# A change to a kernel

A Trainium2 kernel in raw Bass. Each change is traced through the code before it is run; then its result is given, and at the end why.

## The inputs

From the reference program:

~~~python
kernel_name = 'mk_seq_postln_d1_jaxref_r4_c45933'
_drawn_inputs = setup_inputs
def setup_inputs(seed: int=0):
    np.random.seed(seed)
    _w = jnp.asarray
    def _L0_attn_setup():
        import jax, jax.numpy as jnp
        import numpy as np
        K_FACTOR = 0.5
        key = jax.random.key(seed)
        k1, k2, k3, k4 = jax.random.split(key, 4)
        B, S, H, I = (1, 512, 1024, 2752)
        x = jax.random.normal(k1, (B, S, H), dtype=jnp.float32)
        w_gate = jax.random.normal(k2, (I, H), dtype=jnp.float32) * 0.02
        w_up = jax.random.normal(k3, (I, H), dtype=jnp.float32) * 0.02
        w_down = jax.random.normal(k4, (H, I), dtype=jnp.float32) * 0.02
        return {'x': x, 'w_gate': w_gate, 'w_up': w_up, 'w_down': w_down}
    _L0_attn_in = _L0_attn_setup()
    def _L0_ffn_setup():
        import jax, jax.numpy as jnp
        import numpy as np
        LORA_SCALING = 1.0 / 2.0
        def _qlora_linear(x, wq, A, B):
            w = jnp.tile(wq, (1, 4))
            base = x @ w.T
            lora = x @ A.T @ B.T
            return base + lora * LORA_SCALING
        key = jax.random.key(seed)
        ks = jax.random.split(key, 10)
        d, h, r = (1024, 2752, 2)
        return {'x': jax.random.normal(ks[0], (16, 1, d), dtype=jnp.float32), 'w1q': jax.random.normal(ks[1], (h, d // 4), dtype=jnp.float32) * 0.02, 'a1': jax.random.normal(ks[2], (r, d), dtype=jnp.float32) * 0.02, 'b1': jax.random.normal(ks[3], (h, r), dtype=jnp.float32) * 0.02, 'w3q': jax.random.normal(ks[4], (h, d // 4), dtype=jnp.float32) * 0.02, 'a3': jax.random.normal(ks[5], (r, d), dtype=jnp.float32) * 0.02, 'b3': jax.random.normal(ks[6], (h, r), dtype=jnp.float32) * 0.02, 'w2q': jax.random.normal(ks[7], (d, h // 4), dtype=jnp.float32) * 0.02, 'a2': jax.random.normal(ks[8], (r, h), dtype=jnp.float32) * 0.02, 'b2': jax.random.normal(ks[9], (d, r), dtype=jnp.float32) * 0.02}
    _L0_ffn_in = _L0_ffn_setup()
    _d = {'L0_attn_x': _L0_attn_in['x'], 'L0_attn_w_gate': _L0_attn_in['w_gate'], 'L0_attn_w_up': _L0_attn_in['w_up'], 'L0_attn_w_down': _L0_attn_in['w_down'], 'L0_ffn_w1q': _L0_ffn_in['w1q'], 'L0_ffn_a1': _L0_ffn_in['a1'], 'L0_ffn_b1': _L0_ffn_in['b1'], 'L0_ffn_w3q': _L0_ffn_in['w3q'], 'L0_ffn_a3': _L0_ffn_in['a3'], 'L0_ffn_b3': _L0_ffn_in['b3'], 'L0_ffn_w2q': _L0_ffn_in['w2q'], 'L0_ffn_a2': _L0_ffn_in['a2'], 'L0_ffn_b2': _L0_ffn_in['b2']}
    _x0 = _d['L0_attn_x']
    _d['L0_attn_x'] = jax.random.normal(jax.random.fold_in(jax.random.key(seed), 1), (2, 1024, 1024), dtype=_x0.dtype)
    del _x0
    return _d
def setup_inputs(seed=0):
    import zlib
    import numpy as np
    out = dict(_drawn_inputs(seed))
    spreads = {}
    factors = {'L0_ffn_a1': 8.0,
     'L0_ffn_b1': 8.0,
     'L0_ffn_a3': 8.0,
     'L0_ffn_b3': 8.0,
     'L0_ffn_a2': 8.0,
     'L0_ffn_b2': 8.0}
    for name, (base, spread) in spreads.items():
        noise = np.random.default_rng([zlib.crc32(name.encode()), seed]).standard_normal(out[name].shape)
        drawn = base * np.exp(spread * noise) if base else spread * noise
        out[name] = jnp.asarray(drawn.astype(out[name].dtype))
    for name, factor in factors.items():
        out[name] = (out[name] * factor).astype(out[name].dtype)
    return out
~~~

## The kernel

This version passes the check below. Parts that the changes do not touch are left out, as marked.

~~~python
from contextlib import ExitStack
import concourse.bass as bass
from concourse import mybir
F32 = mybir.dt.float32
F32R = mybir.dt.float32r
I8 = mybir.dt.int8
I32 = mybir.dt.int32
ALU = mybir.AluOpType
ACT = mybir.ActivationFunctionType
AX = mybir.AxisListType
P = 128
TOK, H, I = 2048, 1024, 2752
TB = 512
NB = TOK // TB
NT = TB // P
# ... lines 16 to 20 left out
assert sum(WIDTHS) == I
# ... lines 22 to 35 left out
YC = NC - Y_ROWS
J_Y = next(j for j in range(NJ) if SETS[j][-1] >= YC)
J_ORDER = list(range(J_Y, NJ)) + list(range(J_Y - 1, -1, -1))
# ... lines 39 to 46 stand in the diff
IQ = I // Q4
CQ = -(-IQ // P)
LASTQ = IQ - (CQ - 1) * P
PAIR = 2 * LASTQ
R = 2
LORA = 0.5
STEPS = (CQ - 1) * Q4 + Q4 // 2
IB = (CQ - 1) * Q4 * P + Q4 // 2 * PAIR
T2 = PAIR
LR = T2 + R
assert T2 % 32 == 0 and LR <= P
NW2 = 2 * CQ
UP = 32
QUAD = (0, UP, 2 * UP, 3 * UP)
LX = QUAD[-1] + 3 * R
PAIRS = STEPS // 2
# ... lines 63 to 71 stand in the diff
    twos = {2: (0, 1), 3: (2, 3)}
    ones = {2: (0,), 3: (1,), 4: (2,), 5: (3,)}
    return [(j, k, (twos if b == 0 or j == NJ - 1 else ones).get(k, ())) for j, k in at if 0 <= k < GROUPS + 2]
# ... lines 75 to 100 left out
class Steps:
# ... lines 102 to 115 left out
    def end(self, per, count):
        assert self.n == per, (self.n, per)
        base, n = self.outer.pop()
# ... lines 119 to 125 stand in the diff
            return ctx.enter_context(nc.semaphore(name))
        room = 212600
        arena = ctx.enter_context(nc.sbuf_tensor("arena", [P, room], I8))
        start = nc.sbuf_base - room if nc.sbuf_base >= room else 0
        at = {"next": start}
        def sb(name, shape, dt, size, offset=None):
            n = size
            for d in shape[1:]:
                n *= d
            o = at["next"] if offset is None else offset
            if offset is None:
                at["next"] = -(-(o + n) // 32) * 32
                assert at["next"] <= start + room, (name, at["next"] - start)
            at[name] = o
            return nc.alloc_sbuf_tensor_at(name, shape, dt, offset=o)
# ... lines 141 to 154 left out
        junkd = sb("junkd", [P, I], I8, 1)
        junka = sb("junka", [P, I // 2], I8, 1)
        ident = sb("ident", [P, P], F32, 4)
# ... lines 158 to 178 left out
        mv = sb("mv", [P, NT, 2], F32, 4)
        ve = sb("ve", [P, NT], F32, 4)
# ... lines 181 to 187 stand in the diff
        assert at["scr"] + 5 * H <= at["mags"]
        over = {"at": at["v"]}
        def put(name, shape, dt):
            n = 4
            for d in shape[1:]:
                n *= d
            o = over["at"]
            over["at"] = -(-(o + n) // 32) * 32
            return sb(name, shape, dt, 4, offset=o)
        w2h = put("w2h", [P, CQ, H], F32R)
        b13 = put("b13", [P, IB], F32R)
        a13s = put("a13s", [P, KH, LX], F32)
        a2raw = put("a2raw", [P, STEPS, R], F32)
        split_b = put("split_b", [P, 2], F32)
        split_x = put("split_x", [P, 2], F32)
        rep = put("rep", [P, 2, NT, P], F32)
        assert over["at"] <= at["hTh"]
        over["at"] = at["xTh"]
        w2l = put("w2l", [P, CQ, H], F32R)
        w2_in_place = sb("w2_in_place", [P, CQ, H], F32, 4, offset=at["w2l"])
        xa = put("xa", [P, 2, H], F32)
        assert over["at"] <= at["wh"]
        over["at"] = at["hTh"]
        xsh = put("xsh", [P, 2, KQ, TB], F32R)
        xsl = put("xsl", [P, 2, KQ, TB], F32R)
        lx = put("lx", [P, 2, TB], F32R)
        acc = put("acc", [P, 2, R, TB], F32)
        assert over["at"] <= at["y"]
        over["at"] = at["hTl"]
        hq0h = put("hq0h", [P, CQ, TB], F32R)
        hq0l = put("hq0l", [P, CQ, TB], F32R)
        hq1h = put("hq1h", [P, CQ, TB], F32R)
        w13l = put("w13l", [P, 2, 2, 512], F32R)
        assert over["at"] <= at["xTh"]
        over["at"] = at["wh"]
        hq1l = put("hq1l", [P, CQ, TB], F32R)
        w13h = put("w13h", [P, 2, 2, 512], F32R)
        assert over["at"] <= at["sgn"]
        hqh, hql = (hq0h, hq1h), (hq0l, hq1l)
        fold = (sb("fold0", [P, CQ, TB], F32, 4, offset=at["hq0l"]), sb("fold1", [P, CQ, TB], F32, 4, offset=at["hq1l"]))
        w13_in_place = sb("w13_in_place", [P, 2, 2, 512], F32, 4, offset=at["w13l"])
        ya = (sb("ya0", [P, 2, H], F32, 4, offset=at["w13l"]), sb("ya1", [P, 2, H], F32, 4, offset=at["w13h"]))
# ... lines 230 to 236 stand in the diff
        over["at"] = at["sgn"]
        braw = put("braw", [P, IB], F32)
        assert over["at"] <= at["ident"]
        over["at"] = at["scr"]
        rest = put("rest", [P, TB], F32)
        sel = put("sel", [P, R, LR], F32)
        assert over["at"] <= at["mags"]
        halves = sb("halves", [P, KH // 2, P], F32, 4, offset=at["rest"])
        def down_done(name, h):
            c = (at[name] - at[h]) // (TB * 4)
            assert c <= YC
# ... lines 248 to 250 left out
        psum = ctx.enter_context(nc.psum_tensor("banks", [P, 8, 512], F32))
        banks = [psum[:, i, :] for i in range(8)]
# ... lines 253 to 265 left out
        d_done, d_evac = sem("d_done"), sem("d_evac")
        probe, signs = sem("probe"), sem("signs")
        flag_ready = sem("flag_ready")
        x_in, ve_ready, rstd_ready, nb_ready, norm_done, x1_out = (
            sem("x_in"), sem("ve_ready"), sem("rstd_ready"), sem("nb_ready"), sem("norm_done"), sem("x1_out"))
        xa_in = [sem(f"xa_in{i}") for i in range(2)]
        small_in, b_zero, b_in, b_ready, sel_ready = (
            sem("small_in"), sem("b_zero"), sem("b_in"), sem("b_ready"), sem("sel_ready"))
        l_fold = sem("l_fold")
        w13_hi, w13_lo, w13_used = sem("w13_hi"), sem("w13_lo"), sem("w13_used")
        x1t_done, x1t_ready, t1_done, l_ready = sem("x1t_done"), sem("x1t_ready"), sem("t1_done"), sem("l_ready")
        gg_done, uu_done, s_done, h_done, f_done = (
            sem("gg_done"), sem("uu_done"), sem("s_done"), sem("h_done"), sem("f_done"))
        xs_ready = sem("xs_ready")
        a_in, tok_done, xf_out, xf_in = sem("a_in"), sem("tok_done"), sem("xf_out"), sem("xf_in")
        xt_in = [sem(f"xt_in{i}") for i in range(2)]
        rep_ready, xf_turned, xs0_hi, xs0_ready = sem("rep_ready"), sem("xf_turned"), sem("xs0_hi"), sem("xs0_ready")
# ... lines 283 to 286 left out
        passed_dve, passed_pool, passed_pe, passed_sp = (
            sem("passed_dve"), sem("passed_pool"), sem("passed_pe"), sem("passed_sp"))
# ... lines 289 to 309 left out
        def _(sp):
            def load(n, src, cols):
                if n >= RING:
                    sp.wait_ge(pe_used, n - RING + 1)
                sp.sem_inc(passed_sp, 1)
                sp.dma_start(w_in_place[:, ring(n, cols)], src).then_inc(raw_in[n % RING], 16)
            def load_gu(w, base, i):
                load(base + i, w[i, :, 0:width(i // KH)], width(i // KH))
            def load_x(b, k):
                if b:
                    sp.wait_ge(pe_used, gate_at(b) - KH + k + 1)
                sp.sem_inc(passed_sp, 1)
                sp.dma_start(x_in_place[:, k, :], xT[b, :, k * TB:(k + 1) * TB]).then_inc(x_raw[k], 16)
            def send_squares(b, n):
                for j, k, back in sent_at(b, n):
                    o, m = SETS[j][0] * TB, len(SETS[j]) * P
                    bounce = turning[b, j, :, 0:GROUPS * m]
                    if k == 0:
                        sp.wait_ge(squares_done, NT * (NJ * b + j + 1))
                        sp.sem_inc(passed_sp, 1)
                        sp.dma_start(bounce, squares[:, o:o + GROUPS * m]).then_inc(t_out, 16)
                    if back:
                        sp.wait_ge(t_out, 16 * (NJ * b + j + 1))
                        sp.sem_inc(passed_sp, 1)
# ... lines 334 to 337 left out
            def load_a_row(b, c):
                sp.wait_ge(squares_done, NT * NJ * b)
                sp.sem_inc(passed_sp, 1)
                sp.dma_start(v[:, c, I - H:I], arow[:, c, :]).then_inc(a_in, 16)
            def load_tokens(b, t):
                n = NT * b + t
                sp.wait_ge(x1_out, 16 * NT * (b + 1))
                if n >= 2:
                    sp.sem_inc(passed_sp, 1)
                    sp.wait_ge(xf_out, 16 * (n - 1))
                sp.sem_inc(passed_sp, 1)
                sp.dma_start(xt[n % 2][:, :], x1[b, :, t, :]).then_inc(xt_in[n % 2], 16)
            def store_folded(b, t):
                n = NT * b + t
# ... lines 352 to 369 stand in the diff
                        send_squares(b - 1, NG + i)
                    if b == 0 and i < KH // 2:
# ... lines 372 to 385 left out
            def x_tiles(b):
                sp.wait_ge(pe_used, down_at(b) + Y_USED)
                sp.sem_inc(passed_sp, 1)
# ... lines 389 to 406 left out
            def load_b(g, half):
                sp.wait_ge(b_zero, 1)
                for i, src in ((0, b1), (1, b3)):
                    r0 = UP * (2 * half + i) + R * g
# ... lines 411 to 428 stand in the diff
                    sp.wait_ge(w13_used, n - 1)
                else:
                    sp.wait_ge(pe_used, LAST_D + Y_USED)
                if h and p < 2:
                    sp.sem_inc(passed_sp, 1)
                    sp.wait_ge(out_done, 16 * NT * (2 * h - 1))
                for w in range(2):
                    sp.sem_inc(passed_sp, 1)
                    sp.dma_start(w13_in_place[:, n % 2, w, :], w13[p, w, :, :]).then_inc(w13_in[n % 2][w], 16)
            def load_y(b):
                if b % 2 == 0:
                    sp.wait_ge(w13_used, PAIRS * (b // 2 + 1))
                    sp.sem_inc(passed_sp, 1)
                    for i in range(2):
                        sp.dma_start(ya[i][:, :, :], x1[b, :, 2 * i:2 * i + 2, :]).then_inc(y_in[0], 16)
                else:
                    if b == 1:
                        sp.wait_ge(x1_out, 16 * NT * NB)
                    else:
                        sp.wait_ge(out_done, 16 * NT * (b - 1))
                    sp.sem_inc(passed_sp, 1)
                    sp.dma_start(y[:, :, :], x1[b, :, :, :]).then_inc(y_in[1], 16)
# ... lines 451 to 456 stand in the diff
                    load_w2((d - 5) // 2)
                if 12 <= d < 18:
# ... lines 459 to 466 stand in the diff
                load_13(0, p)
# ... lines 468 to 482 stand in the diff
        @block.gpsimd
        def _(pool):
            nc.gpsimd.memset(ident[:], 0.0).then_inc(pool_s, 1)
            pool.wait_ge(pool_s, 1)
            nc.gpsimd.affine_select(out=ident[:], in_=ident[:], compare_op=ALU.not_equal, fill=1.0, base=0,
# ... lines 488 to 492 left out
            def less(hi, lo, landed, done):
                nc.gpsimd.tensor_tensor(lo, landed, hi.bitcast(F32), ALU.subtract).then_inc(done, 1)
# ... lines 495 to 523 left out
            def inv_std(n, whole=slice(0, NT)):
                pool.wait_ge(ve_ready, n + 1)
                nc.gpsimd.tensor_tensor(rstd[:, whole], ve[:, whole], mhalf[:, whole], ALU.pow).then_inc(rstd_ready, 1)
# ... lines 527 to 532 left out
            for b in range(1, NB):
# ... lines 534 to 536 left out
                for i in range(NG):
                    low_gu(up_at(b), i)
                    if i == KH - 1:
                        inv_std(b - 1)
# ... lines 541 to 547 left out
            def low_13(h, p):
                n = PAIRS * h + p
# ... lines 550 to 552 left out
            def low_q(h, c, bb):
                rows = rows_of(c)
                pool.wait_ge(qh_done, FOLDS * h + 2 * c + bb + 1)
                nc.gpsimd.tensor_tensor(hql[bb][0:rows, c, :], fold[bb][0:rows, c, :], hqh[bb][0:rows, c, :].bitcast(F32),
                                        ALU.subtract).then_inc(ql_done, 1)
            def pairs(h):
# ... lines 559 to 566 stand in the diff
                        low_q(h, p // 2, 0)
# ... lines 568 to 573 stand in the diff
            pairs(1)
            inv_std(NB + 2)
            inv_std(2 * NB - 1, FRONT)
            inv_std(2 * NB, BACK)
        @block.scalar
        def _(act):
            st = Steps(act, act_s)
            def high(landed, count, hi, piece):
                act.wait_ge(landed, count)
                nc.scalar.copy(hi, piece).then_inc(hi_done, 1)
# ... lines 584 to 589 left out
            def high_x(b, k):
                act.wait_ge(x_raw[k], 16 * b + 16)
                nc.scalar.copy(xTh[:, k, :], x_in_place[:, k, :]).then_inc(x_hi, 1)
            def evac(b, j):
                if b >= 2 and j == J_A:
                    act.wait_ge(tok_done, NT * (b - 1))
                for t in range(NT):
# ... lines 597 to 603 left out
                    nc.scalar.activation(dst, banks[2 * t + j % 2][:, 0:width(j)], ACT.Silu).then_inc(g_freed, 1)
# ... lines 605 to 629 left out
            def turned(b, n):
                for j, g in cast_at(b, n):
                    if g == 0:
                        act.wait_ge(t_in[j % 2], 16 * GROUPS * (NJ // 2 * b + j // 2 + 1))
                    nc.scalar.copy(h_part(hTh, j, g), h_part(landed, j, g)).then_inc(t_hi, 1)
# ... lines 635 to 641 left out
            def norm(b):
                act.wait_ge(nb_ready, b + 1)
# ... lines 644 to 653 left out
            def norm_x1(b, t):
                norm_tile(t, y[:, t, :])
                send_tile(b, t, y[:, t, :], x1[b, :, t, :], x1_out)
            def norm_out(b, t):
                norm_tile(t, y_tile(b, t))
                send_tile(NB + b, t, y_tile(b, t), out[b, :, t, :], out_done)
            def copy_u(j):
                for t in range(NT):
# ... lines 662 to 665 left out
                    nc.scalar.copy(w0[:, in_chunk(j, t)], banks[2 * t + j % 2][:, 0:width(j)]).then_inc(u0_copied, 1)
# ... lines 667 to 707 left out
                down_then_up(b)
            for d in range(ND):
# ... lines 710 to 715 stand in the diff
                    e = d - (ND - NW2 - 2)
                    c, sl, rows = e // 2, slice((e % 2) * 512, (e % 2 + 1) * 512), rows2_of(e // 2)
                    act.wait_ge(w2_raw[e], 16)
                    nc.scalar.copy(w2h[0:rows, c, sl], w2_in_place[0:rows, c, sl]).then_inc(w2_hi, 1)
            def high_13(h, p):
                n = PAIRS * h + p
                for w in range(2):
                    act.wait_ge(w13_in[n % 2][w], 16 * (n // 2 + 1))
                    if n == 0 and w == 0:
                        act.wait_ge(pe_used, USED2)
# ... lines 726 to 732 stand in the diff
                    act.wait_ge(t1_done, i - 1)
                    act.wait_ge(l_fold, i - 1)
                for n in range(2):
                    nc.scalar.copy(x1T[:, i % 2, 4 * n:4 * n + 4, :].rearrange("p k t -> p (k t)"), banks[5 + n])\
                        .then_inc(x1t_ready, 1)
            def high_q(h, c, bb):
                rows = rows_of(c)
                act.wait_ge(f_done, FOLDS * h + 2 * c + bb + 1)
                nc.scalar.copy(hqh[bb][0:rows, c, :], fold[bb][0:rows, c, :]).then_inc(qh_done, 1)
            def pairs(h):
                for p in range(PAIRS):
                    if p < PAIRS - 1:
                        high_13(h, p + 1)
                    rows = rows_of(p // 2)
                    for bb in range(2):
                        s = number(h, p, bb)
                        if p == bb == 0:
# ... lines 750 to 756 stand in the diff
                        nc.scalar.activation(sg[0:rows, :, :], psum[0:rows, 4 * (s % 2):4 * (s % 2) + 2, :], ACT.Silu)\
                            .then_inc(s_done, 1)
                        if bb == 1 and ends(p):
# ... lines 760 to 778 stand in the diff
                        norm_out(b - 1, 2 * t)
                        norm_out(b - 1, 2 * t + 1)
# ... lines 781 to 783 left out
            for b in range(2):
                for k in range(KQ):
                    high_xf(b, k)
# ... lines 787 to 792 left out
            for n, tiles in ((2 * NB - 1, range(NT - 1)), (2 * NB, (NT - 1,))):
                act.wait_ge(nb_ready, n + 1)
                for t in tiles:
                    norm_out(NB - 1, t)
        @block.vector
        def _(dve):
# ... lines 799 to 822 left out
            def tokens(b, t):
                n = NT * b + t
                x = xt[n % 2]
                if t == 0:
                    dve.wait_ge(a_in, 16 * 2 * R * (b + 1))
                dve.wait_ge(xt_in[n % 2], 16 * (n // 2 + 1))
                for w in range(2):
                    for r in range(R):
                        st.done()
                        step(V.scalar_tensor_tensor(out=junkx[:, :], in0=x[:, :], scalar=1.0, in1=v[:, R * w + r, I - H:I],
                                                    op0=ALU.mult, op1=ALU.mult, accum_out=dots[:, b, t, w, r:r + 1]))
                st.done()
                step(V.tensor_tensor(x[:, 0:H // 2], x[:, 0:H // 2], x[:, H // 2:H], ALU.add))
                st.done()
                V.tensor_tensor(x[:, 0:HQ], x[:, 0:HQ], x[:, HQ:2 * HQ], ALU.add).then_inc(tok_done, 1)
# ... lines 838 to 971 left out
            def take_down(b1, n):
                dve.wait_ge(x_in, 16 * (b1 + 1))
                for t in range(NT):
# ... lines 975 to 979 left out
                    V.tensor_tensor(s, banks[2 * t + n][:, :], s, ALU.add).then_inc(d_evac, 1)
                dve.wait_ge(d_evac, 8 * b1 + 4 * (n + 1))
            def norm_sums(n, tile, tiles=range(NT), whole=slice(0, NT)):
                for t in tiles:
                    for i in range(2):
                        step(V.bn_stats(stats[:, t, i, :], tile(t)[:, i * 512:(i + 1) * 512]))
                    st.done_apart(passed_dve)
                    step(V.bn_aggr(mv[:, t, :], stats[:, t, :, :].rearrange("p n s -> p (n s)")))
                if tiles[-1] == whole.stop - 1:
                    st.done()
                    if n:
                        dve.wait_ge(norm_done, NT * min(n, 2 * NB - 1))
                        dve.sem_inc(passed_dve, 1)
                    V.tensor_scalar(ve[:, whole], mv[:, whole, 1], EPS, None, ALU.add).then_inc(ve_ready, 1)
            def norm_bias(n, whole=slice(0, NT)):
                dve.wait_ge(rstd_ready, n + 1)
                V.scalar_tensor_tensor(out=nbias[:, whole], in0=mv[:, whole, 0], scalar=-1.0, in1=rstd[:, whole], op0=ALU.mult,
                                       op1=ALU.mult).then_inc(nb_ready, 1)
# ... lines 998 to 1005 left out
            def take_up(b):
                masked(b, 0)
                for j in range(NJ):
                    for t in range(NT):
# ... lines 1010 to 1015 left out
                        V.tensor_tensor(s, banks[2 * t + j % 2][:, 0:width(j)], s, ALU.mult).then_inc(u_freed, 1)
# ... lines 1017 to 1023 left out
            def turn(b, j):
# ... lines 1025 to 1029 left out
                for t in range(NT):
                    dve.wait_ge(u_freed, 8 + 4 * NJ * b + 4 * j + t + 1)
                    src = w0[:, in_chunk(j, t)] if b == 0 else v[:, t, cols(j)]
# ... lines 1033 to 1043 left out
            def turned(b, j):
                for g in range(NT):
                    dve.wait_ge(t_hi, NT * (NJ * b + j) + g + 1)
                    V.tensor_tensor(h_part(hTl, j, g), h_part(landed, j, g), h_part(hTh, j, g).bitcast(F32),
                                    ALU.subtract).then_inc(t_lo, 1)
# ... lines 1049 to 1054 left out
            for k in range(KH):
                dve.wait_ge(x_hi, k + 1)
                V.tensor_tensor(xTl[:, k, :], x_in_place[:, k, :], xTh[:, k, :].bitcast(F32), ALU.subtract).then_inc(x_lo, 1)
# ... lines 1058 to 1073 left out
            for b in range(1, NB):
                if b > 1:
                    for j in range(NJ):
# ... lines 1077 to 1079 left out
                        if j < 2:
                            for t in (2 * j, 2 * j + 1):
                                tokens(b - 2, t)
                    dve.wait_ge(xf_out, 16 * NT * (b - 1))
                search(b)
                norm_sums(b - 1, lambda t: y[:, t, :])
                take_up(b)
            def fill(part, value):
                step(V.memset(part, value))
# ... lines 1089 to 1109 stand in the diff
            st.done()
# ... lines 1111 to 1124 stand in the diff
                if i:
                    dve.wait_ge(xs_ready, i)
                st.done()
                V.tensor_tensor(halves[:], x1T[:, i % 2, 0:KH // 2, :], x1T[:, i % 2, KH // 2:KH, :], ALU.add).then_inc(l_fold, 1)
                dve.wait_ge(l_fold, i + 1)
                step(V.tensor_tensor(xf[:], halves[:, 0:KQ, :], halves[:, KQ:2 * KQ, :], ALU.add))
                st.done()
                tt = slice(t * P, (t + 1) * P)
                step(V.tensor_copy(xsh[:, b % 2, :, tt], xf[:]))
# ... lines 1134 to 1143 stand in the diff
                step(V.tensor_scalar(rest[0:LX, :], bank[0:LX, :], split_x[0:LX, 0:1], None, ALU.mult))
                st.done()
                step(V.scalar_tensor_tensor(out=x, in0=x.bitcast(F32), scalar=split_x[0:LX, 1:2],
                                            in1=rest[0:LX, :], op0=ALU.mult, op1=ALU.add))
                st.done()
                dve.sem_inc(l_ready, 1)
            def pair(h, p, bb):
# ... lines 1151 to 1154 left out
                V.tensor_tensor(h2[0:rows, :, :], psum[0:rows, 4 * (s % 2) + 2:4 * (s % 2) + 4, :], sg[0:rows, :, :], ALU.mult)\
                    .then_inc(h_done, 1)
                dve.wait_ge(h_done, s + 1)
# ... lines 1158 to 1168 left out
                for i in range(2):
                    for r in range(R):
                        w, part = a2raw[0:rows, 2 * p + i, r:r + 1], acc[0:rows, bb, r, :]
# ... lines 1172 to 1182 left out
            def low_rank_h(b):
# ... lines 1184 to 1188 left out
                step(V.tensor_copy(hi, banks[4][T2:LR, :]))
                st.done()
                V.tensor_tensor(lo, banks[4][T2:LR, :], hi.bitcast(F32), ALU.subtract).then_inc(t2_ready, 1)
            def take_out(b, t):
                if t == 0:
                    dve.wait_ge(y_in[b % 2], (32, 16)[b % 2] * (b // 2 + 1))
                for n in range(2):
                    dve.wait_ge(e_done, 2 * NT * b + 2 * t + n + 1)
                    s = y_tile(b, t)[:, n * 512:(n + 1) * 512]
                    V.tensor_tensor(s, banks[2 * (t % 2) + n][:, :], s, ALU.add).then_inc(e_evac, 1)
            def pairs(h):
                for p in range(PAIRS):
                    for bb in range(2):
# ... lines 1202 to 1218 stand in the diff
                    if last and t == NT - 2:
                        norm_bias(n, FRONT)
                norm_bias(NB + b + last, BACK if last else slice(0, NT))
            for b in range(2):
                for k in range(KQ):
# ... lines 1224 to 1230 stand in the diff
                second(2 * h + 1)
        @block.tensor
        def _(pe):
# ... lines 1234 to 1238 left out
            def chunk(b, base, j, done, first_waits, takes_x=False):
                for i in range(KH):
# ... lines 1241 to 1245 left out
                    for t in range(NT):
# ... lines 1247 to 1249 left out
                        ins = three(banks[2 * t + j % 2][:, 0:width(j)], xTh[:, i, tt], xTl[:, i, tt], wh[:, w],
# ... lines 1251 to 1254 left out
            def silu_taken(b, n):
                pe.wait_ge(g_freed, 4 * NJ * (b + 1) + n)
                pe.sem_inc(passed_pe, 1)
            def copied(n):
                pe.wait_ge(u0_copied, n)
            def taken_up(b, n):
                pe.wait_ge(u_freed, 8 + 4 * NJ * b + n)
                pe.sem_inc(passed_pe, 1)
# ... lines 1263 to 1281 left out
            def up(b):
                def waits(j, t):
                    if j < 2:
                        pe.wait_ge(d_evac, 8 * (b - 1) + 4 * j + t + 1)
                        pe.sem_inc(passed_pe, 1)
# ... lines 1287 to 1289 left out
            def down(b, bank_waits):
                for d in range(ND):
# ... lines 1292 to 1294 left out
                    if n == 0 and j is not None:
                        pe.wait_ge(t_lo, NT * (NJ * b + j + 1))
                        pe.sem_inc(passed_pe, 1)
                    w = ring(down_at(b) + d)
                    for t in range(NT):
# ... lines 1300 to 1302 left out
                        dst, first, last = banks[2 * t + n][:, :], d < 2, d >= ND - 2
# ... lines 1304 to 1311 left out
            for i in range(24):
                nc.tensor.transpose(banks[7][:, 0:P], ident[:, :], ident[:, :])
# ... lines 1314 to 1320 left out
                down(b - 1, lambda t, n: silu_taken(b, 4 * n + t + 1))
                up(b)
# ... lines 1323 to 1354 stand in the diff
                                           start=k == 0, stop=k == KH - 1)
                ins.then_inc(t1_done, 1)
            def pair(h, p, bb):
                s, c, rows, n = number(h, p, bb), p // 2, rows_of(p // 2), PAIRS * h + p
                if p == 0 and h == 0:
                    pe.wait_ge(xs0_ready, KQ * (bb + 1))
                    if bb == 0:
                        pe.wait_ge(d_evac, 8 * NB)
                    else:
# ... lines 1364 to 1375 stand in the diff
                xh, xl = xsh[:, bb, :, :], xsl[:, bb, :, :]
                for w in range(2):
                    if bb == 0:
                        pe.wait_ge(w13_lo, 2 * n + w + 1)
                        pe.sem_inc(passed_pe, 1)
                    if p:
                        pe.wait_ge((s_done, h_done)[w], s - 1)
                        pe.sem_inc(passed_pe, 1)
                    for i in range(2):
                        if h and p == bb == 0:
                            pe.wait_ge(e_evac, 4 * NT - 3 + 2 * w + i)
                            pe.sem_inc(passed_pe, 1)
                        if h and p == 0 and bb == w == i == 1:
                            pe.wait_ge(l_ready, 4)
                            pe.sem_inc(passed_pe, 1)
                        if h == p == bb == i == 0 and w == 1:
                            pe.wait_ge(xs0_ready, 2 * KQ)
                            pe.sem_inc(passed_pe, 1)
                        dst = banks[4 * (s % 2) + 2 * w + i][0:rows, :]
# ... lines 1395 to 1400 left out
                if h == p == bb == 0:
                    pe.wait_ge(l_ready, 1)
                    pe.sem_inc(passed_pe, 1)
                for i in range(2):
                    mm = slice((2 * p + i) * P, (2 * p + i) * P + rows) if p < PAIRS - 1 else \
                        slice(2 * p * P + i * rows, 2 * p * P + (i + 1) * rows)
                    for w, done in enumerate((gg_done, uu_done)):
                        p0 = QUAD[2 * i + w]
                        nc.tensor.matmul(banks[4 * (s % 2) + 2 * w + i][0:rows, :], b13[p0:p0 + 3 * R, mm],
                                         lx[p0:p0 + 3 * R, bb, :], start=False, stop=True).then_inc(done, 1)
            def low_rank_h(b):
                pe.wait_ge(acc_ready, b + 1)
                pe.sem_inc(passed_pe, 1)
                if b % 2 == 0:
                    pe.wait_ge(s_done, number(b // 2, PAIRS - 1, 1) + 1)
                else:
                    pe.wait_ge(t2_ready, b)
                pe.sem_inc(passed_pe, 1)
                for r in range(R):
                    ins = nc.tensor.matmul(banks[4][0:LR, :], sel[:, r, :], acc[:, b % 2, r, :], start=r == 0, stop=r == R - 1)
                ins.then_inc(t2_done, 1)
            def down_2(b):
                h, bb = b // 2, b % 2
                def bank_waits(t):
                    if bb == 0 and t < 2:
                        pe.wait_ge(h_done, number(h, PAIRS - 1, 0) + 1)
                    else:
                        pe.wait_ge(e_evac, 2 * (NT * b + t - 1))
                    pe.sem_inc(passed_pe, 1)
                def product(t, n, c):
                    rows, w, tt = rows2_of(c), slice(n * 512, (n + 1) * 512), slice(t * P, (t + 1) * P)
                    ins = three(banks[2 * (t % 2) + n][:, :], hqh[bb][0:rows, c, tt], hql[bb][0:rows, c, tt], w2h[0:rows, c, w],
                                w2l[0:rows, c, w], c == 0, c == CQ - 1)
                    if c == CQ - 1:
                        ins.then_inc(e_done, 1)
                def all_but_last(t, n):
# ... lines 1437 to 1447 stand in the diff
                all_but_last(0, 0)
                all_but_last(0, 1)
# ... lines 1450 to 1455 left out
                pe.sem_inc(passed_pe, 1)
# ... lines 1457 to 1464 left out
                for t in range(2, NT):
# ... lines 1466 to 1468 left out
                    turn_next(t)
                    all_but_last(t, 1)
# ... lines 1471 to 1477 stand in the diff
            pe.wait_ge(w2_lo, NW2)
            for h in range(2):
                for p in range(PAIRS):
# ... lines 1481 to 1526 left out
    for at in (0, LASTQ):
# ... lines 1528 to 1546 left out
~~~

## The check

Each version is built for the chip and then run in the instruction-level simulator with its race detector on. The run must end, and the outputs must be finite and agree with the reference within bounds. A version can fail by a data race, a semaphore race, a deadlock, NaN or inf, wrong values, a read of memory that it has not written, or a refusal by the build. The simulator fills memory that was never written with NaN and refuses most reads of bytes that still belong to an earlier tile.

## Change 1, to the kernel above

~~~diff
--- before.py
+++ after.py
@@ -39,8 +39,8 @@
 D_ORDER = [c for j in J_ORDER for c in SETS[j][::-1]]
 Y_USED = 2 * (NC - SETS[J_Y][0])
 assert TAIL == P // 2 and sorted(D_ORDER) == list(range(NC))
-XF_BANKS = ((4, 6, 5), (2, 3, 7))
-FOLDED = [(0, 0), (0, 1), (1, 0), (1, 1), (0, 2), (1, 2)]
+XF_BANKS = ((4, 6, 5), (2, 3, 7), (5, 6, 7))
+FOLDED = [(0, 0), (0, 1), (1, 0), (1, 1), (0, 2), (1, 2), (2, 0), (2, 1), (2, 2)]
 Q4 = 4
 HQ = H // Q4
 KQ = HQ // P
@@ -63,9 +63,9 @@
 FOLDS = 2 * CQ
 SENT_0 = (16, 20, 24, 32, 36, 43)
 CAST_0 = (21, 25, 29, 37, 41, 47)
-A_AT = (8, 11, 12, 13)
-TOKENS_AT = (14, 15, 21, 24)
-STORE_AT = (19, 22, 30, 31)
+A_AT, A_LAST = (8, 11, 12, 13), (6, 8, 10, 12)
+TOKENS_AT, TOKENS_LAST = (14, 15, 21, 24), (13, 14, 21, 23)
+STORE_AT, STORE_LAST = (19, 22, 30, 31), (18, 20, 27, 28)
 def sent_at(b, n):
     first = SENT_0 if b == 0 else [KH * (j + 2) - 1 for j in range(NJ)]
     at = [(j, n - f) for j, f in enumerate(first)]
@@ -119,7 +119,7 @@
         self.base, self.n = base, n + per * count
 def program(nc, xT, xtok, wg, wu, wd, w13, w2, a13, arow, a2, b1, b3, out):
     x1 = nc.dram_tensor("x1", (NB, P, NT, H), F32, kind="Internal").ap()
-    folded = nc.dram_tensor("folded", (2, P, NT * HQ), F32, kind="Internal").ap()
+    folded = nc.dram_tensor("folded", (3, P, NT * HQ), F32, kind="Internal").ap()
     turning = nc.dram_tensor("turning", (NB, NJ, P, NT * CW), F32, kind="Internal").ap()
     with ExitStack() as ctx:
         def sem(name):
@@ -181,7 +181,7 @@
         mhalf = sb("mhalf", [P, NT], F32, 4)
         rstd = sb("rstd", [P, NT], F32, 4)
         nbias = sb("nbias", [P, NT], F32, 4)
-        dots = sb("dots", [P, 2, NT, 2, R], F32, 4)
+        dots = sb("dots", [P, NB - 1, NT, 2, R], F32, 4)
         xt = (sb("xt0", [P, H], F32, 4, offset=at["scr"]), sb("xt1", [P, H], F32, 4, offset=at["junkd"]))
         assert at["junkd"] + 4 * H <= at["ident"]
         junkx = sb("junkx", [P, H], I8, 1, offset=at["scr"] + 4 * H)
@@ -230,7 +230,8 @@
         over["at"] = at["sgn"]
         x1T = put("x1T", [P, 2, KH, P], F32)
         xf = put("xf", [P, KQ, P], F32)
-        assert over["at"] <= at["junkd"]
+        rep2 = put("rep2", [P, NT, P], F32)
+        assert over["at"] <= at["ident"]
         over["at"] = at["sgn"]
         sg = put("sg", [P, 2, TB], F32)
         h2 = put("h2", [P, 2, TB], F32)
@@ -352,18 +353,18 @@
                 sp.wait_ge(tok_done, n + 1)
                 sp.sem_inc(passed_sp, 1)
                 sp.dma_start(folded[b, :, t * HQ:(t + 1) * HQ], xt[n % 2][:, 0:HQ]).then_inc(xf_out, 16)
-            def tokens_at(b, i):
-                if i in A_AT:
-                    load_a_row(b, A_AT.index(i))
-                if i in STORE_AT:
-                    store_folded(b - 2, STORE_AT.index(i))
-                if i in TOKENS_AT:
-                    load_tokens(b - 2, TOKENS_AT.index(i))
+            def tokens_at(b, i, a_at, store_at, load_at):
+                if i in a_at:
+                    load_a_row(b, a_at.index(i))
+                if i in store_at:
+                    store_folded(b - 2, store_at.index(i))
+                if i in load_at:
+                    load_tokens(b - 2, load_at.index(i))
             def load_gate(b):
                 for i in range(NG):
                     load_gu(wg, gate_at(b), i)
                     if b >= 2:
-                        tokens_at(b, i)
+                        tokens_at(b, i, A_AT, STORE_AT, TOKENS_AT)
                     if b == 1:
                         send_squares(0, i)
                     if b >= 2:
@@ -411,18 +412,20 @@
                     sp.dma_start(braw[r0:r0 + R, :], src).then_inc(b_in, 16)
             def load_xa(b, t):
                 sp.wait_ge(x1_out, 16 * NT * (b + 1))
-                i = NT * (b - 2) + t
                 sp.sem_inc(passed_sp, 1)
-                if i < 2:
-                    sp.wait_ge(xf_turned, 6)
+                if t < 2:
+                    sp.wait_ge(xf_turned, (6, 9)[t])
                 else:
-                    sp.wait_ge(x1t_done, i - 1)
+                    sp.wait_ge(x1t_done, t - 1)
                 sp.sem_inc(passed_sp, 1)
-                sp.dma_start(xa[:, i % 2, :], x1[b, :, t, :]).then_inc(xa_in[i % 2], 16)
+                sp.dma_start(xa[:, (t + 1) % 2, :], x1[b, :, t, :]).then_inc(xa_in[t % 2], 16)
             def load_xf(b):
                 sp.wait_ge(xf_out, 16 * NT * (b + 1))
                 sp.sem_inc(passed_sp, 1)
-                sp.dma_start(xa[:, b, :], folded[b, :, :]).then_inc(xf_in, 16)
+                if b == 2:
+                    sp.wait_ge(xf_turned, 2)
+                    sp.sem_inc(passed_sp, 1)
+                sp.dma_start(xa[:, b % 2, :], folded[b, :, :]).then_inc(xf_in, 16)
             def load_13(h, p):
                 n = PAIRS * h + p
                 if n >= 2:
@@ -451,6 +454,7 @@
             for d in range(ND):
                 load_d(NB - 1, d)
                 send_squares(NB - 1, NG + d)
+                tokens_at(NB, d, A_LAST, STORE_LAST, TOKENS_LAST)
                 if d == 5:
                     sp.wait_ge(pe_used, LAST_D)
                 if 5 <= d < 5 + 2 * NW2 and d % 2:
@@ -459,8 +463,8 @@
                     load_b((d - 12) // 2, d % 2)
                 if d == 18:
                     load_small()
-                if d in (20, 22):
-                    load_xf((d - 20) // 2)
+                if d in (33, 35):
+                    load_xf((d - 33) // 2)
                 if d == 26:
                     x_tiles(NB - 1)
             for p in range(2):
@@ -468,15 +472,16 @@
             for h in range(2):
                 for p in range(2, PAIRS):
                     load_13(h, p)
-                    if p == PAIRS - 2:
-                        load_y(2 * h + 1)
-                if h == 0:
-                    load_xa(2, 0)
-                    load_xa(2, 1)
+                    if h == 0 and p == PAIRS - 2:
+                        load_xf(2)
+                    if h and p == PAIRS - 2:
+                        load_y(3)
                 load_y(2 * h)
                 if h == 0:
-                    for i in range(2, 2 * NT):
-                        load_xa(2 + i // NT, i % NT)
+                    load_xa(3, 0)
+                    load_y(1)
+                    for t in range(1, NT):
+                        load_xa(3, t)
                     for p in range(2):
                         load_13(1, p)
             sp.wait_ge(out_done, 16 * NT * NB)
@@ -559,8 +564,6 @@
                 for p in range(PAIRS):
                     if p < PAIRS - 1:
                         low_13(h, p + 1)
-                    if h == p == 0:
-                        inv_std(NB - 1)
                     if p and ends(p - 1):
                         low_q(h, (p - 1) // 2, 1)
                     if ends(p):
@@ -568,6 +571,7 @@
                 low_q(h, CQ - 1, 1)
             low_13(0, 0)
             pairs(0)
+            inv_std(NB - 1)
             inv_std(NB)
             low_13(1, 0)
             inv_std(NB + 1)
@@ -710,6 +714,7 @@
                 high_d(NB - 1, d)
                 turned(NB - 1, NG + d)
                 if d == 29:
+                    act.wait_ge(tok_done, 3 * NT)
                     act.wait_ge(b_in, 16 * 12)
                     nc.scalar.mul(b13[0:LX, :], braw[0:LX, :], LORA).then_inc(b_ready, 1)
                 if d >= ND - NW2 - 2 and d < ND - 2:
@@ -726,7 +731,7 @@
                     nc.scalar.copy(w13h[:, n % 2, w, :], w13_in_place[:, n % 2, w, :]).then_inc(w13_hi, 1)
             def high_xf(b, k):
                 act.wait_ge(xf_turned, FOLDED.index((b, k)) + 1)
-                nc.scalar.copy(xsh[:, b, k, :], banks[XF_BANKS[b][k]]).then_inc(xs0_hi, 1)
+                nc.scalar.copy(xsh[:, b % 2, k, :], banks[XF_BANKS[b][k]]).then_inc(xs0_hi, 1)
             def turned_x(i):
                 act.wait_ge(x1t_done, i + 1)
                 if i >= 2:
@@ -750,7 +755,7 @@
                             if h == 0:
                                 act.wait_ge(b_ready, 2)
                             else:
-                                act.wait_ge(l_fold, 2 * NT)
+                                act.wait_ge(l_fold, NT)
                         act.wait_ge(gg_done, 2 * (s + 1))
                         if s:
                             act.wait_ge(h_done, s)
@@ -760,19 +765,21 @@
                             high_q(h, p // 2, 0)
                         if bb == 0 and p and ends(p - 1):
                             high_q(h, (p - 1) // 2, 1)
-                        if p in (4, 5):
+                        if h and p in (4, 5):
                             if p == 4 and bb == 0:
-                                act.wait_ge(nb_ready, (NB, NB + 2)[h])
-                            t = 2 * (p - 4) + bb
-                            if h == 0:
-                                norm_x1(NB - 1, t)
-                            else:
-                                norm_out(1, t)
+                                act.wait_ge(nb_ready, NB + 2)
+                            norm_out(1, 2 * (p - 4) + bb)
                 high_q(h, CQ - 1, 1)
             def second(b):
+                if b == 0:
+                    for k in range(KQ):
+                        high_xf(2, k)
+                    act.wait_ge(nb_ready, NB)
+                    for t in range(NT):
+                        norm_x1(NB - 1, t)
                 for t in range(NT):
-                    if b + 2 < NB:
-                        turned_x(NT * b + t)
+                    if b == 1:
+                        turned_x(t)
                     if b % 2 and t < 2:
                         if t == 0:
                             act.wait_ge(nb_ready, NB + b)
@@ -1089,21 +1096,26 @@
                 st.done()
             V.memset(braw[:, :], 0.0).then_inc(b_zero, 1)
             turned(NB - 1, NJ - 1)
+            for t in range(NT):
+                tokens(NB - 2, t)
             for part, new, old, n in ((split_b, (LORA, -1.0), (0.0, 1.0), 2 * R), (split_x, (1.0, -1.0), (0.0, 1.0), R)):
                 for i in range(2):
                     fill(part[:, i:i + 1], old[i])
                     for p0 in QUAD:
                         fill(part[p0:p0 + n + R, i:i + 1], new[i])
                         fill(part[p0:p0 + n, i:i + 1], old[i])
+            dve.wait_ge(xf_out, 16 * NT * (NB - 1))
             fill(sel[:, :, :], 0.0)
             for r in range(R):
                 V.memset(sel[:, r, T2 + r:T2 + r + 1], LORA).then_inc(sel_ready, 1)
+            def replicate(to, b):
+                for i in range(2):
+                    for g in range(3):
+                        part = to[:, :, 2 * UP * i:2 * UP * (i + 1)].rearrange("p t (w c) -> p t w c", w=2)
+                        V.tensor_copy(part[:, :, :, R * g:R * (g + 1)], dots[:, b, :, :, :]).then_inc(rep_ready, 1)
             fill(rep[:, :, :, :], 0.0)
             for b in range(2):
-                for i in range(2):
-                    for g in range(3):
-                        part = rep[:, b, :, 2 * UP * i:2 * UP * (i + 1)].rearrange("p t (w c) -> p t w c", w=2)
-                        V.tensor_copy(part[:, :, :, R * g:R * (g + 1)], dots[:, b, :, :, :]).then_inc(rep_ready, 1)
+                replicate(rep[:, b, :, :], b)
             dve.wait_ge(small_in, 16 * 2)
             dve.wait_ge(b_ready, 1)
             step(V.tensor_scalar(braw[0:LX, :], braw[0:LX, :], split_b[0:LX, 0:1], None, ALU.mult))
@@ -1111,14 +1123,16 @@
             V.scalar_tensor_tensor(out=b13[0:LX, :], in0=b13[0:LX, :].bitcast(F32), scalar=split_b[0:LX, 1:2],
                                    in1=braw[0:LX, :], op0=ALU.mult, op1=ALU.add).then_inc(b_ready, 1)
             dve.wait_ge(b_ready, 2)
+            fill(rep2[:, :, :], 0.0)
+            replicate(rep2[:, :, :], 2)
             for n in range(2):
                 take_down(NB - 1, n)
             def low_xf(b, k):
                 dve.wait_ge(xs0_hi, 2 * b + k + 1)
-                V.tensor_tensor(xsl[:, b, k, :], banks[XF_BANKS[b][k]], xsh[:, b, k, :].bitcast(F32), ALU.subtract)\
+                V.tensor_tensor(xsl[:, b % 2, k, :], banks[XF_BANKS[b][k]], xsh[:, b % 2, k, :].bitcast(F32), ALU.subtract)\
                     .then_inc(xs0_ready, 1)
             def fold_x(b, t):
-                i = NT * (b - 2) + t
+                i = t
                 dve.wait_ge(x1t_ready, 2 * (i + 1))
                 if t == 0:
                     dve.wait_ge(uu_done, 4 * PAIRS)
@@ -1134,10 +1148,10 @@
                 st.done()
                 V.tensor_tensor(xsl[:, b % 2, :, tt], xf[:], xsh[:, b % 2, :, tt].bitcast(F32), ALU.subtract).then_inc(xs_ready, 1)
             def low_rank_x(b):
-                if b < 2:
+                if b < NB - 1:
                     dve.wait_ge(xf_turned, FOLDED.index((b, 2)) + 1)
                 else:
-                    dve.wait_ge(t1_done, NT * (b - 1))
+                    dve.wait_ge(t1_done, NT)
                 bank, x = banks[(5, 7, 7, 7)[b]], lx[0:LX, b % 2, :]
                 st.done()
                 step(V.tensor_copy(x, bank[0:LX, :]))
@@ -1202,17 +1216,21 @@
                         pair(h, p, bb)
                         if p == PAIRS - 1:
                             sums_done()
-                        if h == p == 0 and bb == 1:
-                            norm_bias(NB - 1)
             def second(b):
                 low_rank_h(b)
                 last = b == NB - 1
+                if b == 0:
+                    for k in range(KQ):
+                        low_xf(2, k)
+                    low_rank_x(2)
+                    norm_sums(NB - 1, lambda t: y[:, t, :])
+                    norm_bias(NB - 1)
                 for t in range(NT):
-                    if b + 2 < NB:
-                        fold_x(b + 2, t)
+                    if b == 1:
+                        fold_x(3, t)
                     take_out(b, t)
-                    if b + 2 < NB and t == NT - 1:
-                        low_rank_x(b + 2)
+                    if b == 1 and t == NT - 1:
+                        low_rank_x(3)
                     dve.wait_ge(e_evac, 2 * NT * b + 2 * (t + 1))
                     n = NB + b + (last and t == NT - 1)
                     norm_sums(n, lambda t: y_tile(b, t), [t], slice(0, NT) if not last else FRONT if t < NT - 1 else BACK)
@@ -1224,7 +1242,6 @@
                     low_xf(b, k)
             for b in range(2):
                 low_rank_x(b)
-            norm_sums(NB - 1, lambda t: y[:, t, :])
             for h in range(2):
                 pairs(h)
                 second(2 * h)
@@ -1323,32 +1340,38 @@
             down(NB - 1, lambda t, n: taken_up(NB - 1, 4 * (NJ - 2 + n) + t + 1))
             def turn_folded(b, k):
                 bank = XF_BANKS[b][k]
-                pe.wait_ge(d_evac, 8 * (NB - 1) + 4 * (bank % 2) + bank // 2 + 1)
+                if b < 2:
+                    pe.wait_ge(d_evac, 8 * (NB - 1) + 4 * (bank % 2) + bank // 2 + 1)
+                else:
+                    pe.wait_ge(h_done, 2 * PAIRS)
                 pe.sem_inc(passed_pe, 1)
                 if k < KQ:
                     pe.wait_ge(xf_in, 16 * (b + 1))
                 else:
-                    pe.wait_ge(rep_ready, 12)
+                    pe.wait_ge(rep_ready, 6 * (b + 1) if b == 2 else 12)
                 for t in range(NT):
-                    src = xa[:, b, t * HQ + k * P:t * HQ + (k + 1) * P] if k < KQ else rep[:, b, t, :]
+                    if k < KQ:
+                        src = xa[:, b % 2, t * HQ + k * P:t * HQ + (k + 1) * P]
+                    else:
+                        src = rep[:, b, t, :] if b < 2 else rep2[:, t, :]
                     ins = nc.tensor.transpose(banks[bank][:, t * P:(t + 1) * P], src, ident[:, :])
                 ins.then_inc(xf_turned, 1)
             def turn_x(i):
                 pe.wait_ge(xa_in[i % 2], 16 * (i // 2 + 1))
                 if i == 0:
-                    pe.wait_ge(h_done, 2 * PAIRS)
+                    pe.wait_ge(xs0_ready, 3 * KQ)
                 else:
                     pe.wait_ge(x1t_ready, 2 * i)
                 for k in range(KH):
                     ins = nc.tensor.transpose(banks[5 + k // 4][:, (k % 4) * P:(k % 4 + 1) * P],
-                                              xa[:, i % 2, k * P:(k + 1) * P], ident[:, :])
+                                              xa[:, (i + 1) % 2, k * P:(k + 1) * P], ident[:, :])
                 ins.then_inc(x1t_done, 1)
             def low_rank(i):
-                b, t = 2 + i // NT, i % NT
+                t = i
                 pe.wait_ge(x1t_ready, 2 * (i + 1))
                 pe.sem_inc(passed_pe, 1)
                 if t == 0:
-                    pe.wait_ge(l_ready, b)
+                    pe.wait_ge(l_ready, 3)
                     pe.sem_inc(passed_pe, 1)
                 for k in range(KH):
                     ins = nc.tensor.matmul(banks[7][0:LX, t * P:(t + 1) * P], a13s[:, k, :], x1T[:, i % 2, k, :],
@@ -1364,12 +1387,13 @@
                         pe.wait_ge(l_ready, 2)
                     pe.sem_inc(passed_pe, 1)
                 elif p == 0:
-                    pe.wait_ge(xs_ready, NT * (bb + 1))
+                    if bb == 0:
+                        pe.wait_ge(xs0_ready, 3 * KQ)
+                        pe.wait_ge(l_ready, 3)
+                    else:
+                        pe.wait_ge(xs_ready, NT)
                     pe.sem_inc(passed_pe, 1)
-                    if bb == 0:
-                        pe.wait_ge(l_ready, 3)
-                        pe.sem_inc(passed_pe, 1)
-                    pe.wait_ge(x1t_ready, 4 * NT)
+                    pe.wait_ge(x1t_ready, 2 * NT)
                     if bb:
                         pe.wait_ge(t2_ready, 2)
                     pe.sem_inc(passed_pe, 1)
@@ -1437,11 +1461,14 @@
                     for c in range(CQ - 1):
                         product(t, n, c)
                 def turn_next(t):
-                    if b + 2 < NB:
-                        turn_x(NT * b + t)
+                    if b == 0 and t == 0:
+                        for k in range(KQ + 1):
+                            turn_folded(2, k)
+                    if b == 1:
+                        turn_x(t)
                 def low_rank_next(t):
-                    if b + 2 < NB:
-                        low_rank(NT * b + t)
+                    if b == 1:
+                        low_rank(t)
                 bank_waits(0)
                 pe.wait_ge(ql_done, FOLDS * h + 2 * (CQ - 1) + bb)
                 pe.sem_inc(passed_pe, 1)
@@ -1471,7 +1498,7 @@
                     product(t, 1, CQ - 1)
                     low_rank_next(t)
             pe.wait_ge(small_in, 16 * 2)
-            for b, k in FOLDED:
+            for b, k in FOLDED[:6]:
                 turn_folded(b, k)
             pe.wait_ge(b_ready, 2)
             pe.wait_ge(sel_ready, R)
~~~

### Trace

**Step 1, the hunks.**
- `XF_BANKS` and `FOLDED` gain block 2: banks 5, 6, 7 and three entries.
- `A_LAST`, `TOKENS_LAST`, `STORE_LAST` are new. `folded` grows to 3 and `dots` to NB-1 = 3.
- `rep2` goes after `xf` over `sgn`, and its bound becomes `ident`.
- `tokens_at` takes lists. The last down phase calls `tokens_at(NB, d, ...)`.
- `load_xa` serves block 3 only, with slots `(t+1)%2`. `load_xf(2)` is new, and the first two loads move to d = 33, 35.
- `load_y(1)` moves behind `load_xa(3,0)`.
- Pool: `inv_std(NB-1)` moves after `pairs(0)`.
- ACT: `tok_done` wait at d = 29, `high_xf(2,k)` and `norm_x1` in `second(0)`, `l_fold` wait NT.
- DVE: four `tokens(NB-2,t)`, `xf_out` wait, `replicate`, `rep2`. `low_xf(2)`, `low_rank_x(2)` and block 3's norm enter `second(0)`.
- PE: `turn_folded(2,k)` at b = 0, t = 0; `turn_x` and `low_rank` only at b = 1; new waits in `pair`.

**Step 2, sizes.** IQ = 688, CQ = 6, LASTQ = 48, PAIR = 96, STEPS = 22, IB = 2752, LX = 102, KQ = 2, PAIRS = 11. Over `v`: `w2h` 0–24576, `b13` –35584, `a13s` –38848, `a2raw` –39024, `split_b` from 39040, `split_x` from 39072, `rep` 39104–43200. Over `sgn`: `x1T` 0–8192, `xf` –9216, `rep2` –11264. `dots` grows by 64 bytes; the arena total cannot be formed.

**Step 3, do the a rows collide with the overlay?** Row c fills `v[:, c, I-H:I]`, bytes 11008c+6912 to 11008c+11008: 6912–11008, 17920–22016, 28928–33024, 39936–44032. `a13s`, `a2raw` and the splits lie between rows 2 and 3, so `load_small` at d = 18 is clear. ACT writes `b13` at d = 29 and `w2h` from d = 30, both behind `act.wait_ge(tok_done, 3 * NT)`. `rep` is filled by DVE after its own token reads. The old contents of `v` are released by `squares_done, NT * NJ * 4`.

**Step 4, can row 0 at d = 6 stall SP?** The last squares need the last up chunk, whose weights were already sent. The squares DMA for j = NJ-1 starts at NG+7 and waits for the same total. The previous set's returns are issued by NG+4. The definition of `squares` is left out; its gate is on reads of `v`, and the printed lines show no aliasing with `v`.

**Step 5, tokens of block 2.** n = 8..11. Loads at d = 13, 14, 21, 23; stores at 18, 20, 27, 28. n = 8 waits `x1_out` 192 and `xf_out` 112. Could eight stores supply 112 as a mixture? `x1_out` 192 follows DVE's `xf_out` wait for 128 in its b = 3 iteration, so all eight have landed. n = 9 waits 128. n = 10 waits 144, after stores 8 and 9 were both issued. The old list put this load (21) before the second store (22). Here 16 increments over 128 could be a mixture of two DMAs, and the Trainium skill warns that a shared semaphore in flight does not name which one landed. Load 10 overwrites `xt0`, which store 8 reads. This stays open for step 6. n = 11 waits 160, which is both stores.

**Step 6, how the check may see it.** The passing kernel has a similar pair: `load_xf(0)` and `load_xf(1)` are issued from SP on one `xf_in`, nothing between them waits for the first, and PE waits 16 before reading `xa[:, 0]`. That version is stated to pass, so a count shared by two SP DMAs is not refused outright. It is evidence about the check, not an ordering on silicon. Stores 8 and 9 are also separated by at least two weight loads and a token computation. The risk remains.

**Step 7, `xt`, `sel`, `braw`, `rep2`.** `sel` lies over `xt0`; DVE waits `xf_out` 192 before its fill. `rep2` overlaps `braw`'s tail and perhaps `junkd`. Its fill follows `dve.wait_ge(b_ready, 2)` and that same `xf_out` wait. During `pairs(0)`, `sg` and `h2` fill 0–8192, so `rep2` survives. Whether `braw` (11008 bytes) reaches `xt1` depends on the size of `sgn`, which is left out; the old assertion only proves at least 9216 bytes from `sgn` to `junkd`. `fill` ends in `st.done()`, so the copies follow the memset. `rep_ready` reaches 6·3 = 18.

**Step 8, SP, DVE, ACT cycle at d = 18–29?** Store 8 waits for DVE, which first needs `turned(NB-1, NJ-1)`. The casts sit a few steps behind the sends at d = 7–10; exact lines are left out. ACT blocks at d = 29 on tokens loaded by d = 23, and those loads need only weights below 29. No cycle shows.

**Step 9, block 2's transposes.** `load_xf(2)` waits `xf_turned` 2, after (0,0) and (0,1) read `xa[:,0]`; (0,2) reads `rep`. PE waits `h_done` 22, so banks 5–7 of the last odd pair are consumed, silu reads included. `xf_in` 48 is all three loads. ACT's `high_xf(2,k)` waits 7 and 8; PE matmuls complete in order, so block 0's reads of `xsh[:,0]` are over. DVE waits `xs0_hi` 5 and 6. `low_rank_x(2)` waits 9, reads bank 7, writes `lx` slot 0. The banks being turned differ from those being read, and down uses 0–3 while `low_rank_h` uses 4.

**Step 10, block 3.** `load_xa` t = 0 writes slot 1 after `xf_turned` 6, t = 1 slot 0 after 9, t = 2 slot 1 after `x1t_done` 1, t = 3 slot 0 after 2. `turn_x` reads `(i+1)%2`, matching. Banks 5 and 6 are reused after `xs0_ready` 6, bank 7 after `l_ready` 3. ACT's `x1T` over `sg` follows those. Pair h = 1 waits `x1t_ready` 8, `xs_ready` 4, `l_ready` 3 and 4: all totals agree.

**Step 11, norms and `second(0)`.** DVE `norm_sums(3)` makes `ve_ready` 4, Pool answers after `pairs(0)`, `nb_ready` becomes 4, ACT runs `norm_x1` and `x1_out` reaches 256. Only then do `load_xa(3,0)` and `load_y(1)` go. `take_out(0,0)` needs only `load_y(0)`, issued earlier. PE's `e_evac` waits need DVE, which waits on ACT's casts, which need PE's transposes; these need nothing later. `norm_sums(4)` waits `norm_done` 16, produced by `norm_x1`. No circle.

**Step 12, weighing.** No fault is certain. The riskiest new access is load n = 10 into `xt0` on the `xf_out` 144 wait, which is closed only by the check's apparent tolerance in step 6; should it object, a semaphore race would come first. The other risky access, `high_xf(2,k)` over `xsh` slot 0, is closed by its `xf_turned` wait. The forecast is a pass, with that reservation.

Verdict before the run: it passes the check (chance of passing: 66 in 100).

### Result

The version failed with a semaphore race.

~~~text
SemaphoreRace: SP (I-2308) waits for semaphore $182 xf_out >= 144, which can be met by SP (I-2288) (incremented it to 144) and also by SP (I-2301) (incremented it to 160): on hardware the wait may pass after either.
~~~

## Why change 1 failed

Another version passed the same check. Against the failing version:

~~~diff
--- before.py
+++ after.py
@@ -64,8 +64,8 @@
 SENT_0 = (16, 20, 24, 32, 36, 43)
 CAST_0 = (21, 25, 29, 37, 41, 47)
 A_AT, A_LAST = (8, 11, 12, 13), (6, 8, 10, 12)
-TOKENS_AT, TOKENS_LAST = (14, 15, 21, 24), (13, 14, 21, 23)
-STORE_AT, STORE_LAST = (19, 22, 30, 31), (18, 20, 27, 28)
+TOKENS_AT, TOKENS_LAST = (14, 15, 21, 24), (13, 14, 20, 23)
+STORE_AT, STORE_LAST = (19, 22, 30, 31), (18, 21, 27, 28)
 def sent_at(b, n):
     first = SENT_0 if b == 0 else [KH * (j + 2) - 1 for j in range(NJ)]
     at = [(j, n - f) for j, f in enumerate(first)]
~~~

`xf_out` counts all the folded stores. Eight earlier stores bring it to 128. In the last phase `STORE_LAST` puts store 8 at d = 18 and store 9 at d = 20, while `TOKENS_LAST` puts load 10 at d = 21. That load waits `16 * (n - 1)` = 144, meant as "store 8 has finished reading `xt[0]`". Store 9 is already issued by then, and nothing waits for store 8 in between. The message's counts 144 and 160 fit stores 8 and 9; that I-2288 and I-2301 are those two is likely, not named.

The rule comes from the message and from the DMA page: two DMAs in flight on one semaphore can fill each other's count. Load 10 rewrites `xt[0]`, the source of store 8.

The repair moves load 10 to d = 20 and store 9 to d = 21. At the 144 wait only store 8 can supply the last 16. That is a cure. `TOKENS_AT` and `STORE_AT` (21 before 22) protected the same functions in the passing kernel.

On a chip the wait can pass early, as the page reports for trn2. Whether bytes of `xt[0]` would then actually be damaged was not run; the page refuses queue or engine placement as a substitute for the completion wait.

The trace in hindsight. Step 5 found the exact wait and the changed order: "The old list put this load (21) before the second store (22)". Step 6 then discounted it by comparison with `xf_in`, whose two loads share a count in a version that passed. That showed only that the checker raised nothing at that wait. It did not order stores 8 and 9, and the printed code does not show why the `xf_in` wait is accepted. It also remains in the repaired version, and a simulator pass clears nothing for the chip.

The "two weight loads and a token computation" order nothing either: `tok_done` says that DVE finished, not that store 8 landed. Step 12 therefore wrongly wrote "No fault is certain". The printed lists sufficed: 144 is awaited at d = 21, with stores from d = 18 and d = 20 both able to raise `xf_out`.

The conditional remark in step 12, that a semaphore race would come first, was right.

To carry over. When a change retimes DMAs that share one completion semaphore, list at each intermediate wait the DMAs already issued. If one beyond the awaited count is among them and is not ordered after the completion of those that the wait counts, the count no longer names the intended DMA, unless earlier waits already show that those have landed.
